# A change to a kernel

A Trainium2 kernel in raw Bass. Each change is traced through the code before it is run; then its result is given, and at the end why.

## The inputs

The reference program's inputs, by name, type and shape:

~~~text
x: float32 [2, 1024, 256]
ctx_1024: float32 [2, 154, 256]
mask_1x1xSxS2_bk1: bool [1, 1, 1024, 154]
L0_xattn_Wq: float32 [256, 1024]
L0_xattn_bq: float32 [1024]
L0_xattn_Wk: float32 [256, 1024]
L0_xattn_bk: float32 [1024]
L0_xattn_Wv: float32 [256, 1024]
L0_xattn_bv: float32 [1024]
L0_xattn_Wo: float32 [1024, 256]
L0_xattn_bo: float32 [256]
L0_ffn_norm_g: float32 [256]
L0_ffn_norm_b: float32 [256]
L0_ffn_slot_g: float32 [256]
L0_ffn_slot_b: float32 [256]
L0_ffn_scale: float32 [1]
L0_ffn_slot_embeds: float32 [16, 64, 256]
L0_ffn_Wg: float32 [16, 256, 512]
L0_ffn_bg: float32 [16, 512]
L0_ffn_Wu: float32 [16, 256, 512]
L0_ffn_bu: float32 [16, 512]
L0_ffn_Wd: float32 [16, 512, 256]
L0_ffn_bd: float32 [16, 256]
~~~

## The kernel

This version passes the check below. Parts that the changes do not touch are left out, as marked.

~~~python
from contextlib import ExitStack
import concourse.bass as bass
from concourse import mybir
P = 128
F32 = mybir.dt.float32
F32R = mybir.dt.float32r
BF16 = mybir.dt.bfloat16
U8 = mybir.dt.uint8
ALU = mybir.AluOpType
ACT = mybir.ActivationFunctionType
AX = mybir.AxisListType.X
EPS = 1e-5
MASKED = -1e30
FAR = 3e38
NS, NT, NA = 3, 2, 3
WK, WV, WQ, WO = range(4)
LOW_DVE = ((WK, 0), (WK, 1), (WQ, 0))
PROLOGUE = [
    ("cT", 0), ("zeros", 0), ("warm", 4), ("zeros", 1), ("split", WK, 0), ("LN", 0), ("cT", 1), ("bk",),
    ("split", WQ, 0), ("K", 0), ("XN", 0), ("warm", 4), ("K", 1), ("xT", 0, 0), ("xT", 0, 1), ("mask",),
    ("split", WK, 1), ("Q", 0, 0), ("K", 2), ("zeros", 3), ("split", WV, 0),
]
EARLY = {
# ... lines 24 to 38 left out
STEP = "R1 S00 S01 PV0 T0 LN R0 PV1 Q0 XN S10 Q1 T2 S11 T1 xT0 Y0 xT1 Y1"
LATER_DVE = {
# ... lines 41 to 44 left out
LATER_ACT = {
# ... lines 46 to 49 left out
LATER_POOL = {
# ... lines 51 to 54 left out
A_LATE = 2
FIRST_LOW_DVE = ((0, 2), (1, 0))
FIRST_AT = {9: [('C', 0)], 10: [('C', 1)], 11: [('C', 2)], 12: [('W', 0, 0)], 13: [('B', 0), ('W', 0, 1)], 14: [('W', 0, 2), ('B', 1), ('W', 1, 2)]}
SLOTS_TAIL = [
    ("sT", 15), ("GU", 0), ("W", 1, 0), ("W", 1, 1),
]
EXPERTS_TAIL = [
    ("HT", 14), ("EO", 13), ("CT", 0, 0), ("HT", 15), ("CT", 0, 1), ("EO", 14), ("EO", 15), ("COa", 0),
]
SLOTS_HEAD = [
    ("H", 0), ("MX", 1, 0), ("H", 1), ("D", 0), ("MX", 1, 1), ("MB", 1, 0),
]
LOGITS_AT = {8: [('MX', 0, 0)], 10: [('MB', 0, 0), ('MX', 0, 1)], 12: [('MB', 0, 1)], 13: [('E', 0)], 14: [('E', 1)], 15: [('E', 2)]}
LATER_SLOTS_ACT = {
    "GU": 3.5, ("E", 0): 4, ("E", 1): 4, ("E", 2): 7, "sT": 2,
}
LATER_SLOTS_DVE = {
    "GU": 3.5, "L": 1, "A": 4, "E": 1, ("C", 2): 0.5,
}
LATER_SLOTS_POOL = {
    "E": 1.5, ("C", 0): 1, ("L", 14): -4, ("L", 13): 0.5, "L": 0.5, ("C", 1): 2, ("E", 8): 3.5,
}
LATER_EXPERTS_ACT = {
    "C": 2, ("EO", 14): -0.5,
}
LATER_EXPERTS_DVE = {
    "HT": -2, "GU": -1, "C": -0.5,
}
STORE_LAG = 3
PASSES = ((0, 0), (1, 0), (0, 1))
LEFT_LAST = ((0, 0), (0, 1), (1, 0))
def attention_schedule(groups, quads):
    steps = groups * quads
    order = []
    for n in range(steps + 2):
        g, q = divmod(n, quads)
        now, nxt, last, before = n < steps, n + 1 < steps, 1 <= n <= steps, n >= 2
        norm, result = q == 1 and g + 1 < groups, q == 1 and g >= 1
        parts = {"Q0": [("Q", n + 1, 0)] * nxt, "Q1": [("Q", n + 1, 1)] * nxt,
                 "S00": [("S", n, 0, 0)] * now, "S01": [("S", n, 0, 1)] * now,
                 "S10": [("S", n, 1, 0)] * now, "S11": [("S", n, 1, 1)] * now,
                 "R0": [("R", n, 0)] * now, "R1": [("R", n - 1, 1)] * last,
                 "T0": [("T", n - 1, 0)] * last, "T1": [("T", n - 1, 1)] * last, "T2": [("T", n - 1, 2)] * last,
                 "PV0": [("PV", n - 2, 0)] * before, "PV1": [("PV", n - 2, 1)] * before,
                 "LN": [("LN", g + 1)] * norm, "XN": [("XN", g + 1)] * norm,
                 "Y0": [("Y", g - 1, 0)] * result, "Y1": [("Y", g - 1, 1)] * result,
                 "xT0": [("xT", g + 1, 0)] * (q == quads - 2 and g + 1 < groups and now),
                 "xT1": [("xT", g + 1, 1)] * (q == quads - 2 and g + 1 < groups and now)}
        for part in STEP.split():
            order += parts[part]
    return order
def part(ev):
    return {"S": lambda: f"S{ev[2]}{ev[3]}", "T": lambda: f"T{ev[2]}", "Q": lambda: f"Q{ev[2]}",
            "PV": lambda: f"PV{ev[2]}", "R": lambda: f"R{ev[2]}", "Y": lambda: f"Y{ev[2]}",
            "xT": lambda: f"xT{ev[2]}"}.get(ev[0], lambda: ev[0])()
def later(order, by):
    at = [i + by.get(ev, by.get(part(ev), by.get(ev[0], 0))) for i, ev in enumerate(order)]
    return [order[i] for i in sorted(range(len(order)), key=lambda i: (at[i], i))]
def in_order(order, *numbers):
    for no in numbers:
        kept = [no[ev] for ev in order if ev in no]
        assert kept == sorted(kept), "an engine's events leave the order of the counts that it raises"
def program(nc, io):
# ... lines 118 to 124 left out
    B, N, D = x.shape
    SK = ctx.shape[1]
    DM = Wq.shape[1]
    DH = 64
    E, SLOTS, _ = slot_embeds.shape
    F = Wg.shape[2]
    KD = D // P
    TILES = B * N // P
    TB = N // P
    GROUPS = TILES // 2
    PAIRS = DM // P
    QUADS = PAIRS // 2
    TAIL = SK - P
    PK = 2 * SK
    T4 = 4 * TAIL
    ES = E * SLOTS
    ST = ES // P
    FT = F // P
    DN = D + 2
    assert D == 2 * P and DM == 1024 and ES == 1024 and F == 512 and B == 2 and T4 <= P
    prologue = list(PROLOGUE)
    attention = []
    for ev in attention_schedule(GROUPS, QUADS):
        attention += EARLY.get(ev, []) + [ev]
    last_q, last_y = attention.index(("Q", GROUPS * QUADS - 1, 1)), attention.index(("Y", GROUPS - 1, 0))
    tail = attention[last_q + 1:last_y]
    for t in range(ST):
        at = (t + 1) * len(tail) // ST
# ... lines 153 to 157 left out
    tail = tail[:N2_AT] + [("N2", 0), ("N2", 1), ("N2", 2)] + tail[N2_AT:] + [("x2T", 0)]
# ... lines 159 to 164 left out
    LAST_K, LAST_V = [[ev for ev in first if ev[0] == kind][-1] for kind in ("K", "V")]
# ... lines 166 to 195 left out
    acc_no, t_no, s_no, high_no, v_no, tail_no = {}, {}, {}, {}, {}, {}
# ... lines 197 to 215 left out
    def sb(stack, name, shape, dt=F32):
        return stack.enter_context(nc.sbuf_tensor(name, shape, dt))
    def halves(stack, name, shape):
        return [sb(stack, name + "_high", shape, F32R), sb(stack, name + "_low", shape, F32R)]
    def weight_halves(stack, name, shape):
        high = sb(stack, name + "_high", shape, F32R)
        at = -(-nc.sbuf_base // 32) * 32
        low = sb(stack, name + "_low", shape, F32R)
        return [high, low, nc.alloc_sbuf_tensor_at(name + "_raw", shape, F32, offset=at)]
    def sem(name):
        return top.enter_context(nc.semaphore(name))
    ident = sb(top, "ident", [P, P])
# ... lines 228 to 241 left out
    att = ExitStack()
    kbd = sb(att, "kbd", [P, B, 2, PAIRS, PK], F32R)
    def small(name, half, at, shape, dt=F32):
        return nc.alloc_sbuf_tensor_at(name, shape, dt, offset=room + 4 * (half * PAIRS * PK + at))
# ... lines 246 to 248 left out
    bv_c = sb(att, "bv_c", [P, PAIRS])
    maskb = sb(att, "maskb", [P, TB, SK], BF16)
    wvo = weight_halves(att, "wvo", [P, 2 * DM])
    wv = [w[:, :].rearrange("p (k n) -> p k n", k=KD) for w in wvo]
    wo = [w[:, :].rearrange("p (k n) -> p k n", k=PAIRS) for w in wvo]
    vm = halves(att, "vm", [P, B, PAIRS, 3 * DH])
    vt = halves(att, "vt", [T4, B, QUADS, 4 * DH])
    xn = sb(att, "xn", [P, 2, D])
    bst = sb(att, "bst", [P, 2, 6])
    bmv = sb(att, "bmv", [P, 2, 2])
    rstd = sb(att, "rstd", [P, 2, 2])
    bst2 = sb(att, "bst2", [P, 6])
    norm2 = sb(att, "norm2", [P, 6, 2])
    nmin = sb(att, "nmin", [P, 2, 2, 2, 2])
    psums = sb(att, "psums", [P, 2, 2, 2, 2])
    prec = sb(att, "prec", [P, 2, 2, 2, 2])
    xT = halves(att, "xT", [P, KD, 2 * P])
    qT = halves(att, "qT", [P, 2, 2, 2 * P])
    expo = sb(att, "expo", [P, 2, 2, 2, 2, SK])
    prob = sb(att, "prob", [P, 2, 2, 4, P])
    prob_t = sb(att, "prob_t", [P, 2, 2, 4, TAIL])
    pro = ExitStack()
    wk = weight_halves(pro, "wk", [P, KD, DM])
    mask_u8 = sb(pro, "mask_u8", [P, TB, SK], U8)
    ctx_main = sb(pro, "ctx_main", [P, B, D])
    ctx_tail = sb(pro, "ctx_tail", [TAIL, B, D])
    cT = halves(pro, "cT", [P, KD, B, SK])
    cT4 = halves(pro, "cT4", [P, KD, B, 4, TAIL])
    v_f = sb(pro, "v_f", [T4, 2, 4 * DH])
    quad_mask = sb(pro, "quad_mask", [T4, 4, DH])
    pro.close()
    loop = ExitStack()
    pT = halves(loop, "pT", [P, 2, 5, 2 * P])
    oT = halves(loop, "oT", [P, PAIRS, 2 * P])
    loop.close()
    att.close()
    ffn = ExitStack()
    sb(ffn, "room", [P, 2 * PAIRS * PK])
    sT = halves(ffn, "sT", [P, KD, E, B, SLOTS])
# ... lines 288 to 304 left out
    at = (ST + 1) * D
# ... lines 306 to 317 left out
    RAW = 6
# ... lines 319 to 321 left out
    BW = 2 * F + D
# ... lines 323 to 340 left out
    ps = top.enter_context(nc.psum_tensor("ps", [P, 8, 512], F32))
    def acc(no):
        return ps[:, NS + NT + no % NA, :]
    def exp_of(n):
        return ps[:, 2 * (n % 2):2 * (n % 2) + 2, :].rearrange("p c (t n) -> p (c t) n", n=P)
# ... lines 346 to 352 left out
    d_out = [sem(f"d_out{i}") for i in range(2)]
    const_pool, const_dve, mask_ready = sem("const_pool"), sem("const_dve"), sem("mask_ready")
    zeros_ready, bk_ready = sem("zeros_ready"), sem("bk_ready")
    acc_full, acc_high, acc_free = sem("acc_full"), sem("acc_high"), sem("acc_free")
    split_high = [sem(f"w{w}_high") for w in ("k", "v", "q", "o")]
    split_low = [sem(f"w{w}_low") for w in ("k", "v", "q", "o")]
    v_high, vt_high, v_low, vm_zeros = sem("v_high"), sem("vt_high"), sem("v_low"), sem("vm_zeros")
    cT4_ready = sem("cT4_ready")
    var_ready, rstd_ready, xn_ready, xbo_ready = sem("var_ready"), sem("rstd_ready"), sem("xn_ready"), sem("xbo_ready")
    s_full, s_min, s_exp = sem("s_full"), sem("s_min"), sem("s_exp")
    recip_ready, norm_ready = sem("recip_ready"), sem("norm_ready")
    t_full, t_high, t_free = sem("t_full"), sem("t_high"), sem("t_free")
    mv2_ready, rstd2_ready = sem("mv2_ready"), sem("rstd2_ready")
    dve_step, pool_step = sem("dve_step"), sem("pool_step")
# ... lines 367 to 377 left out
    ATT_END = acc_no[("Y", GROUPS - 1, 1)] + 1
    SLOTS_END = acc_no[("sT", B * ST - 1)] + 1
    def wait_used(eng, ev):
        eng.wait_ge(acc_free, acc_no[ev] + 1)
    def wait_high(eng, ev):
        eng.wait_ge(acc_high, high_no[ev] + 1)
    def wait_done(eng, ev):
        eng.wait_ge(acc_full, acc_no[ev] + 1)
    def low_made(e, w):
        if e < 2:
            return first_low[e][w], 1
        return (gate_low, up_low, down_low)[w], low_no[e, w]
    def weight_piece(e, w):
        if (e, w) == (E - 1, 2):
            return [w_gu[s][:, E % 2, 0].rearrange("p k n -> p (k n)").rearrange("p (f d) -> p f d", f=FT)
                    for s in range(2)]
        return [(w_gu[s][:, e % 2, w] if w < 2 else w_d[s][:, e % 2]) for s in range(2)]
    def weight_half(i, c):
        parts = [wk, wvo, wkq, wvo][i]
        if parts is wvo:
            parts = [w[:, :].rearrange("p (k n) -> p k n", k=KD) for w in parts]
        return [w[:, :, c * 512:(c + 1) * 512] for w in parts]
    def key_blocks(p, src):
        keys = src[:, 0:B * SK].rearrange("p (b s) -> p b s", b=B)
        return [(slice(0, DH), slice(0, SK), keys[0:DH]), (slice(DH, P), slice(SK, PK), keys[DH:P])]
    def keys_over(eng):
        wait_done(eng, LAST_K)
        eng.wait_ge(mask_ready, 1)
    def values_over(eng):
        wait_done(eng, LAST_V)
        eng.wait_ge(v_low, 2 * B)
    block = top.enter_context(nc.Block())
    @block.sync
    def _(sp):
        sp.dma_start(ctx_main[:], ctx[:, 0:P].rearrange("b p d -> p b d")).then_inc(d_ctx, 16)
        sp.dma_start(ctx_tail[:], ctx[:, P:SK].rearrange("b p d -> p b d")).then_inc(d_ctx, 16)
        weights = [w.rearrange("(k p) n -> p k n", p=P) for w in (Wk, Wv, Wq)]
        def load_half(i, c):
            sp.dma_start(weight_half(i, c)[2], weights[i][:, :, c * 512:(c + 1) * 512]).then_inc(d_w[i][c], 16)
# ... lines 417 to 433 left out
        sp.dma_start(wo[2], Wo.rearrange("(k p) n -> p k n", p=P)).then_inc(d_w[WO][0], 16)
        sp.wait_ge(s_full, s_no[("S", GROUPS // B * QUADS - 1, 1, 1)] + 1)
        sp.dma_start(se[:], slot_embeds.rearrange("(t e) s d -> (e s) t d", e=P // SLOTS)).then_inc(d_se, 16)
        sp.dma_start(sg_b[:], slot_g.unsqueeze(0).to_broadcast([P, D])).then_inc(d_se, 16)
        sp.dma_start(sb_b[:], slot_b.unsqueeze(0).to_broadcast([P, D])).then_inc(d_se, 16)
        sp.dma_start(sc_b[:], scale.unsqueeze(0).to_broadcast([P, 1])).then_inc(d_se, 16)
        l_t = logits_dram.rearrange("(t p) s -> p t s", p=P)
        for i in range(TILES):
# ... lines 442 to 448 left out
        for bias, at in ((bg, 0), (bu, F), (bd, 2 * F)):
# ... lines 450 to 473 left out
    def _(pool):
        steps = [0]
        def link(ins):
            steps[0] += 1
            ins.then_inc(pool_step, 1)
            pool.wait_ge(pool_step, steps[0])
        link(pool.memset(ident[:], 0.0))
        link(pool.affine_select(out=ident[:], in_=ident[:], compare_op=ALU.not_equal, fill=1.0, base=0,
                                pattern=[[-1, P]], channel_multiplier=1))
        pool.tensor_copy(ident16[:], ident[:]).then_inc(const_pool, 1)
        def step(ev):
            if ev[0] == "zeros":
                pairs = slice(2 * ev[1], 2 * ev[1] + 2)
                link(pool.memset(kbd[0:DH, :, :, pairs, SK:PK].rearrange("p b s q k -> p (b s) q k").bitcast(F32), 0.0))
                link(pool.memset(kbd[DH:P, :, :, pairs, 0:SK].rearrange("p b s q k -> p (b s) q k").bitcast(F32), 0.0))
                pool.engine_nop().then_inc(zeros_ready, 1)
                if ev[1] == 1:
                    link(pool.memset(quad_mask[:], 1.0))
                    link(pool.affine_select(out=quad_mask[:], in_=quad_mask[:], compare_op=ALU.is_ge, fill=0.0, base=0,
                                            pattern=[[-TAIL, 4], [0, DH]], channel_multiplier=1))
                    pool.affine_select(out=quad_mask[:], in_=quad_mask[:], compare_op=ALU.is_ge, fill=0.0,
                                       base=TAIL - 1, pattern=[[TAIL, 4], [0, DH]], channel_multiplier=-1)\
                        .then_inc(const_pool, 1)
            elif ev[0] == "split" and ev[1:] not in LOW_DVE:
                _, i, c = ev
                high, low, raw = weight_half(i, c)
                pool.wait_ge(split_high[i], c + 1)
                pool.tensor_tensor(low, raw, high, ALU.subtract).then_inc(split_low[i], 1)
            elif ev[0] == "LN":
                g = ev[1]
# ... lines 504 to 508 left out
            elif ev[0] == "XB" or (ev[0] == "XN" and ev[1]):
# ... lines 510 to 513 left out
                pool.tensor_tensor(x1[:, 2 * g:2 * g + 2], x1[:, 2 * g:2 * g + 2],
                                   bo_b[:].unsqueeze(1).to_broadcast([P, 2, D]), ALU.add).then_inc(xbo_ready, 1)
            elif ev[0] == "R":
                _, n, pp = ev
                pool.wait_ge(recip_ready, 2 * n + pp + 1)
                if n >= 2:
                    pool.wait_ge(t_full, 3 * (n - 2) + 3)
                heads = slice(2 * pp, 2 * pp + 2)
                pool.tensor_tensor(prob[:, n % 2, :, heads, :], expo[:, n % 2, pp, :, :, 0:P],
                                   prec[:, n % 2, pp].unsqueeze(3).to_broadcast([P, 2, 2, P]), ALU.mult)
                pool.tensor_tensor(prob_t[:, n % 2, :, heads, :], expo[:, n % 2, pp, :, :, P:SK],
                                   prec[:, n % 2, pp].unsqueeze(3).to_broadcast([P, 2, 2, TAIL]), ALU.mult)\
                    .then_inc(norm_ready, 1)
            elif ev[0] == "Y" and ev[2] == 1:
                g = ev[1]
                pool.wait_ge(mv2_ready, 2 * g + 2)
                v = mv2[:, 2 * g:2 * g + 2, 1]
# ... lines 531 to 549 left out
            elif ev[0] == "x2T":
                i = ev[1]
                pool.wait_ge(x2_high, i + 1)
                pool.tensor_tensor(x2[1][:, i, 0:D], x2f[:, i % 3], x2[0][:, i, 0:D], ALU.subtract).then_inc(x2_low, 1)
            elif ev[0] == "E":
                n = ev[1]
# ... lines 556 to 567 left out
        def weight_low(e, w):
            i = piece_no[e, w]
            pool.wait_ge(w_high, i + 1)
            high, low = weight_piece(e, w)
            pool.tensor_tensor(low, w_raw[:, i % RAW].rearrange("p (k n) -> p k n", k=KD if w == 0 else FT), high,
                               ALU.subtract).then_inc(low_made(e, w)[0], 1)
        for ev in order_pool + later(logits + slots, LATER_SLOTS_POOL):
            step(ev)
# ... lines 576 to 579 left out
    def _(act):
        def high_half(ev, dst, src, bias=0.0):
            wait_done(act, ev)
            act.activation(dst, src, ACT.Identity, bias=bias).then_inc(acc_high, 1)
        def split_weights(i, c):
            if i != WO or c == 0:
                act.wait_ge(d_w[i][c], 16)
            if i == WO:
                wait_done(act, LAST_V)
            high, _, raw = weight_half(i, c)
            act.activation(high, raw, ACT.Identity, scale=DH ** -0.5 if i == WK else 1.0).then_inc(split_high[i], 1)
        def weights_high(e, w):
            i = piece_no[e, w]
            act.wait_ge(d_raw[i % RAW], 16 * (i // RAW + 1))
            if e >= 2:
                act.wait_ge(gu_full, e - (w < 2)) if w < 2 or e == E - 1 else wait_done(act, ("EO", e - 2))
            else:
                wait_done(act, ("D", (B * ST - 3 if w == 2 else ST - 1) if e == 0 else B * ST - (2 if w == 2 else 1)))
            act.copy(weight_piece(e, w)[0],
                     w_raw[:, i % RAW].rearrange("p (k n) -> p k n", k=KD if w < 2 else FT)).then_inc(w_high, 1)
        def step(ev):
            no = acc_no.get(ev)
# ... lines 602 to 611 left out
                    ins = act.activation(kbd[at, :, 0, p, cols], src, ACT.Identity, bias=bk_c[at, p:p + 1])
                ins.then_inc(acc_high, 1)
            elif ev[0] == "V":
                _, b, c, t = ev
                if t == 0:
                    wait_done(act, ev)
                    act.copy(vm[0][:, b, 4 * c:4 * c + 4, :].rearrange("p q (a d) -> p q a d", a=3)[:, :, 0:3:2],
                             acc(no).rearrange("p (q a d) -> p q a d", q=4, a=2)).then_inc(v_high, 1)
            elif ev[0] == "VH":
                _, b, c = ev
                wait_used(act, ("V", b, c, 1))
                act.copy(vt[0][:, b, 2 * c:2 * c + 2, :], v_f[:]).then_inc(vt_high, 1)
            elif ev[0] == "xT":
                high_half(ev, xT[0][:, ev[2]], acc(no)[:, 0:2 * P])
            elif ev[0] == "Q":
                _, n, pp = ev
                p = 2 * (n % QUADS) + pp
                if n == 0:
# ... lines 630 to 640 left out
            elif ev[0] == "T":
                _, n, t = ev
                k = t_no[ev]
                act.wait_ge(t_full, k + 1)
                if n == 0:
                    keys_over(act)
                if n >= 2:
                    wait_done(act, ("PV", n - 2, 1))
                rows, tiles = (P, 2) if t < 2 else (T4, 1)
                act.copy(pT[0][0:rows, n % 2, 2 * t:2 * t + tiles],
                         ps[0:rows, NS + k % NT, 0:tiles * 2 * P].rearrange("p (t n) -> p t n", t=tiles))\
                    .then_inc(t_high, 1)
            elif ev[0] == "PV":
                _, n, pp = ev
                p = 2 * (n % QUADS) + pp
                if n == 0:
                    values_over(act)
                high_half(ev, oT[0][:, p], acc(no)[:, 0:2 * P], bv_c[:, p:p + 1])
# ... lines 659 to 661 left out
            elif ev[0] == "x2T":
                i = ev[1]
                high_half(ev, x2T[0][:, i % 2], acc(no)[:, 0:2 * P].rearrange("p (k s) -> p k s", k=KD))
                if i == 0:
                    act.wait_ge(acc_free, ATT_END)
                act.copy(x2[0][:, i, 0:D], x2f[:, i % 3]).then_inc(x2_high, 1)
            elif ev[0] == "L":
                i = ev[1]
                act.wait_ge(l_full, i + 1)
                for c in range(2):
                    act.copy(lsb[:, i, c * 512:(c + 1) * 512], ps[:, 2 * (i % 2) + c, :]).then_inc(l_ready, 1)
            elif ev[0] == "E":
                n = ev[1]
# ... lines 675 to 680 left out
            elif ev[0] == "H":
# ... lines 682 to 688 left out
                act.wait_ge(d_exp, n + 1)
                act.copy(disp[0][n % 3], exp_of(n)).then_inc(d_high, 1)
            elif ev[0] == "sT":
                b, t = divmod(ev[1], ST)
# ... lines 693 to 699 left out
            elif ev == ("B", 1):
                act.wait_ge(d_bias, 48)
                act.wait_ge(const_dve, 3)
                act.copy(b_row[0:E], b_raw[:]).then_inc(b_high, 1)
            elif ev[0] == "GU":
                e = ev[1]
                act.wait_ge(gu_full, e + 1)
                if e >= 1:
                    act.wait_ge(hid_ready, e)
                act.activation(gate[:], ps[:, 2 * (e % 2), :], ACT.Gelu).then_inc(gate_ready, 1)
                if e + 2 < E:
                    weights_high(e + 2, 0)
# ... lines 712 to 746 left out
    def _(dve):
        steps = [0]
        def link(ins):
            steps[0] += 1
            ins.then_inc(dve_step, 1)
            dve.wait_ge(dve_step, steps[0])
        def low_half(ev, dst, src, high, bias=None):
            dve.wait_ge(acc_high, high_no[ev] + 1)
            if bias is None:
                dve.tensor_tensor(dst, src, high, ALU.subtract).then_inc(acc_free, 1)
            else:
                dve.scalar_tensor_tensor(out=dst, in0=src, scalar=bias, in1=high, op0=ALU.add, op1=ALU.subtract)\
                    .then_inc(acc_free, 1)
# ... lines 760 to 762 left out
        def weight_low(e, w):
            i = piece_no[e, w]
            high, low = weight_piece(e, w)
            dve.wait_ge(w_high, i + 1)
            dve.tensor_tensor(low, w_raw[:, i % RAW].rearrange("p (k n) -> p k n", k=KD if w < 2 else FT), high,
                              ALU.subtract).then_inc(low_made(e, w)[0], 1)
        for s in range(2):
            dve.memset(vm[s][:].rearrange("p b q (a d) -> p (b q) a d", a=3)[:, :, 1].bitcast(F32), 0.0)\
                .then_inc(vm_zeros, 1)
        def step(ev):
            no = acc_no.get(ev)
            if ev[0] == "cT":
                k = ev[1]
                low_half(ev, cT[1][:, k], acc(no)[:, 0:B * SK].rearrange("p (b s) -> p b s", b=B), cT[0][:, k])
            elif ev[0] == "cT4":
                wait_used(dve, ("cT", KD - 1))
                for s in range(2):
                    for kk in range(KD):
                        ins = dve.tensor_copy(cT4[s][:, kk],
                                              cT[s][:, kk, :, P:SK].unsqueeze(2).to_broadcast([P, B, 4, TAIL]))
                ins.then_inc(cT4_ready, 1)
            elif ev[0] == "split" and ev[1:] in LOW_DVE:
                _, i, c = ev
                high, low, raw = weight_half(i, c)
                dve.wait_ge(split_high[i], c + 1)
                if i == WK:
                    dve.scalar_tensor_tensor(out=low, in0=raw, scalar=DH ** -0.5, in1=high, op0=ALU.mult,
                                             op1=ALU.subtract).then_inc(split_low[i], 1)
                else:
                    dve.tensor_tensor(low, raw, high, ALU.subtract).then_inc(split_low[i], 1)
            elif ev[0] == "bk":
                dve.wait_ge(d_bk, 16)
                dve.tensor_scalar(bk_c[:], bk_c[:], DH ** -0.5, None, ALU.mult).then_inc(bk_ready, 1)
            elif ev[0] == "mask":
                dve.wait_ge(d_mask, 16)
                dve.tensor_scalar(maskb[:], mask_u8[:], MASKED, None, ALU.mult).then_inc(mask_ready, 1)
            elif ev[0] == "K":
                p = ev[1]
# ... lines 801 to 804 left out
                    ins = dve.scalar_tensor_tensor(out=kbd[at, :, 1, p, cols], in0=src, scalar=bk_c[at, p:p + 1],
                                                   in1=kbd[at, :, 0, p, cols], op0=ALU.add, op1=ALU.subtract)
                ins.then_inc(acc_free, 1)
            elif ev[0] == "V":
                _, b, c, t = ev
                if t == 0:
                    src = acc(no).rearrange("p (q a d) -> p q a d", q=4, a=2)
                    view = [v[:, b, 4 * c:4 * c + 4, :].rearrange("p q (a d) -> p q a d", a=3)[:, :, 0:3:2] for v in vm]
                    dve.wait_ge(v_high, v_no[ev] + 1)
                    dve.tensor_tensor(view[1], src, view[0], ALU.subtract).then_inc(acc_free, 1)
                else:
                    wait_done(dve, ev)
                    if tail_no[ev]:
                        dve.wait_ge(v_low, tail_no[ev])
                    else:
                        dve.wait_ge(const_pool, 2)
                    dve.tensor_tensor(v_f[:], acc(no)[0:T4, :].rearrange("p (q n) -> p q n", q=2),
                                      quad_mask[:].rearrange("p a d -> p (a d)").unsqueeze(1).to_broadcast([T4, 2, 4 * DH]),
                                      ALU.mult).then_inc(acc_free, 1)
            elif ev[0] == "VL":
                _, b, c = ev
                tail = ("V", b, c, 1)
                wait_used(dve, tail)
                dve.wait_ge(vt_high, tail_no[tail] + 1)
                dve.tensor_tensor(vt[1][:, b, 2 * c:2 * c + 2, :], v_f[:], vt[0][:, b, 2 * c:2 * c + 2, :],
                                  ALU.subtract).then_inc(v_low, 1)
            elif ev[0] == "LN":
                g = ev[1]
                dve.wait_ge(d_x_rest if g else d_x, 16)
                for j in range(2):
                    ins = dve.bn_stats(bst[:, j], x1[:, 2 * g + j])
                link(ins)
# ... lines 837 to 871 left out
            elif ev[0] == "R":
                _, n, pp = ev
                dve.wait_ge(s_exp, s_no[("S", n, pp, 1)] + 1)
                if n >= 2:
                    dve.wait_ge(norm_ready, 2 * (n - 2) + pp + 1)
                dve.reciprocal(prec[:, n % 2, pp], psums[:, n % 2, pp]).then_inc(recip_ready, 1)
            elif ev[0] == "T":
                _, n, t = ev
                k = t_no[ev]
                dve.wait_ge(t_high, k + 1)
                if n == 0:
                    keys_over(dve)
                rows, tiles = (P, 2) if t < 2 else (T4, 1)
                dve.tensor_tensor(pT[1][0:rows, n % 2, 2 * t:2 * t + tiles],
                                  ps[0:rows, NS + k % NT, 0:tiles * 2 * P].rearrange("p (t n) -> p t n", t=tiles),
                                  pT[0][0:rows, n % 2, 2 * t:2 * t + tiles], ALU.subtract).then_inc(t_free, 1)
            elif ev[0] == "PV":
                _, n, pp = ev
                p = 2 * (n % QUADS) + pp
                if n == 0:
                    values_over(dve)
                low_half(ev, oT[1][:, p], acc(no)[:, 0:2 * P], oT[0][:, p], bv_c[:, p:p + 1])
# ... lines 894 to 916 left out
            elif ev[0] == "SB":
# ... lines 918 to 922 left out
                dve.scalar_tensor_tensor(out=se[:, t], in0=se[:, t], scalar=srs[:, 1, t:t + 1], in1=sb_b[:],
                                         op0=ALU.mult, op1=ALU.add).then_inc(se_ready, 1)
            elif ev[0] == "seT":
                t = ev[1]
# ... lines 927 to 929 left out
            elif ev[0] == "N2":
# ... lines 931 to 936 left out
                dve.tensor_scalar(x2f[:, i % 3], x1[:, i], mv2[:, i, 0:1], rstd2[:, i:i + 1],
                                  ALU.subtract, ALU.mult).then_inc(x2_centered, 1)
            elif ev[0] == "x2T":
                i = ev[1]
# ... lines 941 to 1038 left out
            elif ev[0] == "CT":
# ... lines 1040 to 1043 left out
                dve.tensor_tensor(combT[1][at].rearrange("p t n -> p (t n)"), ps[:, k % 4, :],
                                  combT[0][at].rearrange("p t n -> p (t n)"), ALU.subtract).then_inc(ct_low, 1)
            elif ev[0] == "CO":
                i = ev[1]
# ... lines 1048 to 1052 left out
                dve.scalar_tensor_tensor(out=outb[:, i % 2], in0=acc(no)[:, 0:D], scalar=crec[:, i:i + 1],
                                         in1=x1[:, i], op0=ALU.mult, op1=ALU.add).then_inc(out_ready, 1)
                dve.wait_ge(out_ready, i + 1)
                dve.engine_nop().then_inc(acc_free, 1)
        for ev in order_dve + later(logits + slots, LATER_SLOTS_DVE):
            step(ev)
# ... lines 1059 to 1061 left out
    def _(pe):
        def bank(ev):
            no = acc_no[ev]
            if no >= NA:
                pe.wait_ge(acc_free, no - NA + 1)
            return acc(no)
        pe.wait_ge(const_pool, 1)
        def combine_over(dst, i, parts, first, last):
            pe.wait_ge(ct_low, 2 * i + 2)
            wait_used(pe, ("EO", E - 1 if last else E - 3))
            for r, (s, m) in enumerate(PASSES):
                for t in parts:
                    ins = pe.matmul(dst[:, 0:D], combT[s][:, i % 2, t], eo[m][:, i // TB, t],
                                    start=(first and r == 0 and t == parts[0]), stop=(last and r == 2 and t == ST - 1))
            return ins
        def step(ev):
# ... lines 1078 to 1081 left out
            elif ev[0] == "cT":
                dst = bank(ev)
                k = ev[1]
                if k == 0:
                    pe.wait_ge(d_ctx, 32)
                for b in range(B):
                    pe.transpose(dst[:, b * SK:b * SK + P], ctx_main[:, b, k * P:(k + 1) * P], ident[:])
                    ins = pe.transpose(dst[:, b * SK + P:(b + 1) * SK], ctx_tail[:, b, k * P:(k + 1) * P],
                                       ident[0:TAIL, 0:TAIL])
                ins.then_inc(acc_full, 1)
            elif ev[0] == "K":
                p = ev[1]
                dst = bank(ev)
                if p == 0:
                    wait_used(pe, ("cT", KD - 1))
                pe.wait_ge(split_low[WK], 1 + p // 4)
                for n, (s, m) in enumerate(PASSES):
# ... lines 1099 to 1103 left out
            elif ev[0] == "V":
                _, b, c, t = ev
                dst = bank(ev)
                pe.wait_ge(split_high[WV], 1 + c)
                if t == 1:
                    pe.wait_ge(cT4_ready, 1)
                rows = P if t == 0 else T4
                for n, (s, m) in enumerate(PASSES):
                    if m == 1:
                        pe.wait_ge(split_low[WV], 1 + c)
                    for k in range(KD):
                        lhs = cT[s][:, k, b, 0:P] if t == 0 else cT4[s][:, k, b].rearrange("p a t -> p (a t)")
                        ins = pe.matmul(dst[0:rows, :], lhs, wv[m][:, k, c * F:(c + 1) * F],
                                        start=(n == 0 and k == 0), stop=(n == 2 and k == KD - 1))
                ins.then_inc(acc_full, 1)
            elif ev[0] == "xT":
                _, g, k = ev
                dst = bank(ev)
# ... lines 1122 to 1140 left out
            elif ev[0] == "S":
# ... lines 1142 to 1148 left out
                if s_i >= NS:
                    pe.wait_ge(s_min, s_i - NS + 1)
                wait_high(pe, ("Q", n, pp))
                dst = ps[:, s_i % NS, 0:PK]
# ... lines 1153 to 1158 left out
            elif ev[0] == "T":
                _, n, t = ev
                k = t_no[ev]
                if k >= NT:
                    pe.wait_ge(t_free, k - NT + 1)
                pe.wait_ge(norm_ready, 2 * n + 1 + (t > 0))
                for j in range(2):
                    if t < 2:
                        for h in range(2):
                            ins = pe.transpose(ps[:, NS + k % NT, (2 * h + j) * P:(2 * h + j + 1) * P],
                                               prob[:, n % 2, j, 2 * t + h, 0:P], ident[:])
                    else:
                        ins = pe.transpose(ps[0:T4, NS + k % NT, j * P:(j + 1) * P],
                                           prob_t[:, n % 2, j].rearrange("p h k -> p (h k)"), ident[:])
                ins.then_inc(t_full, 1)
            elif ev[0] == "PV":
                _, n, pp = ev
                g, q = divmod(n, QUADS)
                b, p = 2 * g // TB, 2 * q + pp
                dst = bank(ev)
                both = max(t_no["T", n, pp], t_no["T", n, 2]) + 1
                pe.wait_ge(t_high, both)
                if n == 0:
                    pe.wait_ge(v_low, 2 * B)
                    pe.wait_ge(vm_zeros, 2)
                    wait_used(pe, LAST_V)
                for r, (s, m) in enumerate(PASSES):
                    if m == 1:
                        pe.wait_ge(t_free, both)
                    for h in range(2):
                        pe.matmul(dst[:, 0:2 * P], vm[s][:, b, p, h * DH:h * DH + P], pT[m][:, n % 2, 2 * pp + h],
                                  start=(r == 0 and h == 0), stop=False)
                    ins = pe.matmul(dst[:, 0:2 * P], vt[s][:, b, q, pp * P:(pp + 1) * P], pT[m][0:T4, n % 2, 4],
                                    start=False, stop=(r == 2))
                ins.then_inc(acc_full, 1)
            elif ev[0] == "Y":
                _, g, j = ev
                dst = bank(ev)
                for p in range(PAIRS):
                    if p >= PAIRS - 2:
                        wait_high(pe, ("PV", QUADS * g + QUADS - 1, p - PAIRS + 2))
                    if g == 0 and p == 0:
                        pe.wait_ge(split_low[WO], 2)
                    for r, (s, m) in enumerate(LEFT_LAST):
                        if s == 1 and p >= PAIRS - 2:
                            wait_used(pe, ("PV", QUADS * g + QUADS - 1, p - PAIRS + 2))
                        ins = pe.matmul(dst[:, 0:D], oT[s][:, p, j * P:(j + 1) * P], wo[m][:, p],
                                        start=(p == 0 and r == 0), stop=(p == PAIRS - 1 and r == 2))
# ... lines 1207 to 1221 left out
            elif ev[0] == "L":
# ... lines 1223 to 1226 left out
                elif i == 0:
                    pe.wait_ge(s_min, len(s_no))
                    pe.wait_ge(t_free, len(t_no))
                    wait_used(pe, ("seT", ST - 1))
                for c in range(2):
# ... lines 1232 to 1337 left out
_INS = ['x', 'ctx_1024', 'mask_1x1xSxS2_bk1', 'L0_xattn_Wq', 'L0_xattn_bq', 'L0_xattn_Wk', 'L0_xattn_bk',
# ... lines 1339 to 1341 left out
def kernel(**inputs):
# ... lines 1343 to 1348 left out
    for name in _INS:
        a = _np.ascontiguousarray(inputs[name])
        arrays[f"in_{name}_dram"] = a
        io[name] = nc.dram_tensor(f"in_{name}_dram", a.shape, _mybir.dt.from_np(a.dtype), kind="ExternalInput").ap()
    shape = inputs["x"].shape
    slots = inputs["L0_ffn_slot_embeds"].shape
    io["out"] = nc.dram_tensor("out_0_dram", shape, _mybir.dt.float32, kind="ExternalOutput").ap()
    io["logits"] = nc.dram_tensor("logits_dram", (shape[0] * shape[1], slots[0] * slots[1]),
# ... lines 1357 to 1361 left out
~~~

## The check

Each version is built for the chip and then run in the instruction-level simulator with its race detector on. The run must end, and the outputs must be finite and agree with the reference within bounds. A version can fail by a data race, a semaphore race, a deadlock, NaN or inf, wrong values, a read of memory that it has not written, or a refusal by the build. The simulator fills memory that was never written with NaN and refuses most reads of bytes that still belong to an earlier tile. The race detector takes semaphore waits and drains, with what follows from them, as order. Queue order serves between TensorE's matmuls and transposes, except in the row-tile case below; on another engine it does not order a compute instruction's write after an earlier compute instruction's read, whatever the distance. It also counts as data races, when nothing orders them, two engines on one PSUM bank and 32-partition quadrant, reads included; two matmuls from different row tiles of one tiling mode into one bank and quadrant; and two Pool instructions in which different Q7 cores both read or both write the same 16 partitions, the cores being counted from each operand's start partition. A wait on an engine's compute instruction covers its earlier compute instructions. Most reads of SBUF or PSUM bytes last written under another tensor's name are refused, padding included.

## Change 1, to the kernel above

~~~diff
--- before.py
+++ after.py
@@ -134,14 +134,15 @@
     GROUPS = TILES // 2
     PAIRS = DM // P
     QUADS = PAIRS // 2
-    TAIL = SK - P
+    TAIL = P // 4
+    MAIN = SK - TAIL
+    REST = SK - P
     PK = 2 * SK
-    T4 = 4 * TAIL
     ES = E * SLOTS
     ST = ES // P
     FT = F // P
     DN = D + 2
-    assert D == 2 * P and DM == 1024 and ES == 1024 and F == 512 and B == 2 and T4 <= P
+    assert D == 2 * P and DM == 1024 and ES == 1024 and F == 512 and B == 2 and TAIL <= SK <= P + TAIL
     prologue = list(PROLOGUE)
     attention = []
     for ev in attention_schedule(GROUPS, QUADS):
@@ -252,7 +253,8 @@
     wv = [w[:, :].rearrange("p (k n) -> p k n", k=KD) for w in wvo]
     wo = [w[:, :].rearrange("p (k n) -> p k n", k=PAIRS) for w in wvo]
     vm = halves(att, "vm", [P, B, PAIRS, 3 * DH])
-    vt = halves(att, "vt", [T4, B, QUADS, 4 * DH])
+    vt_high = sb(att, "vt_high", [P, B, QUADS, 4 * DH], F32R)
+    vt_low = sb(att, "vt_low", [P, B, QUADS, 4 * DH], F32R)
     xn = sb(att, "xn", [P, 2, D])
     bst = sb(att, "bst", [P, 2, 6])
     bmv = sb(att, "bmv", [P, 2, 2])
@@ -265,20 +267,21 @@
     xT = halves(att, "xT", [P, KD, 2 * P])
     qT = halves(att, "qT", [P, 2, 2, 2 * P])
     expo = sb(att, "expo", [P, 2, 2, 2, 2, SK])
-    prob = sb(att, "prob", [P, 2, 2, 4, P])
+    prob = sb(att, "prob", [P, 2, 2, 4, MAIN])
     prob_t = sb(att, "prob_t", [P, 2, 2, 4, TAIL])
     pro = ExitStack()
     wk = weight_halves(pro, "wk", [P, KD, DM])
     mask_u8 = sb(pro, "mask_u8", [P, TB, SK], U8)
     ctx_main = sb(pro, "ctx_main", [P, B, D])
-    ctx_tail = sb(pro, "ctx_tail", [TAIL, B, D])
+    ctx_tail = sb(pro, "ctx_tail", [REST, B, D])
     cT = halves(pro, "cT", [P, KD, B, SK])
     cT4 = halves(pro, "cT4", [P, KD, B, 4, TAIL])
-    v_f = sb(pro, "v_f", [T4, 2, 4 * DH])
-    quad_mask = sb(pro, "quad_mask", [T4, 4, DH])
+    v_f = sb(pro, "v_f", [P, 2, 4 * DH])
+    quad_mask = sb(pro, "quad_mask", [P, 4, DH])
     pro.close()
     loop = ExitStack()
-    pT = halves(loop, "pT", [P, 2, 5, 2 * P])
+    pT = halves(loop, "pT", [P, 2, 4, 2 * P])
+    pTt = sb(loop, "pT_tail", [P, 2, 2, 2 * P], F32R)
     oT = halves(loop, "oT", [P, PAIRS, 2 * P])
     loop.close()
     att.close()
@@ -356,7 +359,7 @@
     acc_full, acc_high, acc_free = sem("acc_full"), sem("acc_high"), sem("acc_free")
     split_high = [sem(f"w{w}_high") for w in ("k", "v", "q", "o")]
     split_low = [sem(f"w{w}_low") for w in ("k", "v", "q", "o")]
-    v_high, vt_high, v_low, vm_zeros = sem("v_high"), sem("vt_high"), sem("v_low"), sem("vm_zeros")
+    v_high, vt_rounded, v_low, v_zeros = sem("v_high"), sem("vt_rounded"), sem("v_low"), sem("v_zeros")
     cT4_ready = sem("cT4_ready")
     var_ready, rstd_ready, xn_ready, xbo_ready = sem("var_ready"), sem("rstd_ready"), sem("xn_ready"), sem("xbo_ready")
     s_full, s_min, s_exp = sem("s_full"), sem("s_min"), sem("s_exp")
@@ -488,12 +491,10 @@
                 link(pool.memset(kbd[DH:P, :, :, pairs, 0:SK].rearrange("p b s q k -> p (b s) q k").bitcast(F32), 0.0))
                 pool.engine_nop().then_inc(zeros_ready, 1)
                 if ev[1] == 1:
-                    link(pool.memset(quad_mask[:], 1.0))
-                    link(pool.affine_select(out=quad_mask[:], in_=quad_mask[:], compare_op=ALU.is_ge, fill=0.0, base=0,
-                                            pattern=[[-TAIL, 4], [0, DH]], channel_multiplier=1))
-                    pool.affine_select(out=quad_mask[:], in_=quad_mask[:], compare_op=ALU.is_ge, fill=0.0,
-                                       base=TAIL - 1, pattern=[[TAIL, 4], [0, DH]], channel_multiplier=-1)\
-                        .then_inc(const_pool, 1)
+                    link(pool.memset(quad_mask[:], 0.0))
+                    for a in range(4):
+                        link(pool.memset(quad_mask[a * TAIL:(a + 1) * TAIL, a % 2::2, :], 1.0))
+                    pool.engine_nop().then_inc(const_pool, 1)
             elif ev[0] == "split" and ev[1:] not in LOW_DVE:
                 _, i, c = ev
                 high, low, raw = weight_half(i, c)
@@ -519,9 +520,9 @@
                 if n >= 2:
                     pool.wait_ge(t_full, 3 * (n - 2) + 3)
                 heads = slice(2 * pp, 2 * pp + 2)
-                pool.tensor_tensor(prob[:, n % 2, :, heads, :], expo[:, n % 2, pp, :, :, 0:P],
-                                   prec[:, n % 2, pp].unsqueeze(3).to_broadcast([P, 2, 2, P]), ALU.mult)
-                pool.tensor_tensor(prob_t[:, n % 2, :, heads, :], expo[:, n % 2, pp, :, :, P:SK],
+                pool.tensor_tensor(prob[:, n % 2, :, heads, :], expo[:, n % 2, pp, :, :, 0:MAIN],
+                                   prec[:, n % 2, pp].unsqueeze(3).to_broadcast([P, 2, 2, MAIN]), ALU.mult)
+                pool.tensor_tensor(prob_t[:, n % 2, :, heads, :], expo[:, n % 2, pp, :, :, MAIN:SK],
                                    prec[:, n % 2, pp].unsqueeze(3).to_broadcast([P, 2, 2, TAIL]), ALU.mult)\
                     .then_inc(norm_ready, 1)
             elif ev[0] == "Y" and ev[2] == 1:
@@ -615,12 +616,12 @@
                 _, b, c, t = ev
                 if t == 0:
                     wait_done(act, ev)
-                    act.copy(vm[0][:, b, 4 * c:4 * c + 4, :].rearrange("p q (a d) -> p q a d", a=3)[:, :, 0:3:2],
-                             acc(no).rearrange("p (q a d) -> p q a d", q=4, a=2)).then_inc(v_high, 1)
+                    act.copy(vm[0][0:MAIN, b, 4 * c:4 * c + 4, :].rearrange("p q (a d) -> p q a d", a=3)[:, :, 0:3:2],
+                             acc(no)[0:MAIN].rearrange("p (q a d) -> p q a d", q=4, a=2)).then_inc(v_high, 1)
             elif ev[0] == "VH":
                 _, b, c = ev
                 wait_used(act, ("V", b, c, 1))
-                act.copy(vt[0][:, b, 2 * c:2 * c + 2, :], v_f[:]).then_inc(vt_high, 1)
+                act.copy(vt_high[:, b, 2 * c:2 * c + 2, :], v_f[:]).then_inc(vt_rounded, 1)
             elif ev[0] == "xT":
                 high_half(ev, xT[0][:, ev[2]], acc(no)[:, 0:2 * P])
             elif ev[0] == "Q":
@@ -646,10 +647,14 @@
                     keys_over(act)
                 if n >= 2:
                     wait_done(act, ("PV", n - 2, 1))
-                rows, tiles = (P, 2) if t < 2 else (T4, 1)
-                act.copy(pT[0][0:rows, n % 2, 2 * t:2 * t + tiles],
-                         ps[0:rows, NS + k % NT, 0:tiles * 2 * P].rearrange("p (t n) -> p t n", t=tiles))\
-                    .then_inc(t_high, 1)
+                src = ps[:, NS + k % NT, :].rearrange("p (t n) -> p t n", t=2)
+                if t < 2:
+                    ins = act.copy(pT[0][0:MAIN, n % 2, 2 * t:2 * t + 2], src[0:MAIN])
+                else:
+                    for pp in range(2):
+                        own = slice(64 * pp, 64 * pp + 64)
+                        ins = act.copy(pTt[own, n % 2, pp], src[own, 0])
+                ins.then_inc(t_high, 1)
             elif ev[0] == "PV":
                 _, n, pp = ev
                 p = 2 * (n % QUADS) + pp
@@ -768,7 +773,10 @@
                               ALU.subtract).then_inc(low_made(e, w)[0], 1)
         for s in range(2):
             dve.memset(vm[s][:].rearrange("p b q (a d) -> p (b q) a d", a=3)[:, :, 1].bitcast(F32), 0.0)\
-                .then_inc(vm_zeros, 1)
+                .then_inc(v_zeros, 1)
+        for pp in range(2):
+            dve.memset(vt_low[64 - 64 * pp:P - 64 * pp, :, :, pp * P:(pp + 1) * P].rearrange("p b q n -> p (b q) n")
+                       .bitcast(F32), 0.0).then_inc(v_zeros, 1)
         def step(ev):
             no = acc_no.get(ev)
             if ev[0] == "cT":
@@ -779,7 +787,7 @@
                 for s in range(2):
                     for kk in range(KD):
                         ins = dve.tensor_copy(cT4[s][:, kk],
-                                              cT[s][:, kk, :, P:SK].unsqueeze(2).to_broadcast([P, B, 4, TAIL]))
+                                              cT[s][:, kk, :, MAIN:SK].unsqueeze(2).to_broadcast([P, B, 4, TAIL]))
                 ins.then_inc(cT4_ready, 1)
             elif ev[0] == "split" and ev[1:] in LOW_DVE:
                 _, i, c = ev
@@ -808,8 +816,8 @@
             elif ev[0] == "V":
                 _, b, c, t = ev
                 if t == 0:
-                    src = acc(no).rearrange("p (q a d) -> p q a d", q=4, a=2)
-                    view = [v[:, b, 4 * c:4 * c + 4, :].rearrange("p q (a d) -> p q a d", a=3)[:, :, 0:3:2] for v in vm]
+                    src = acc(no)[0:MAIN].rearrange("p (q a d) -> p q a d", q=4, a=2)
+                    view = [v[0:MAIN, b, 4 * c:4 * c + 4, :].rearrange("p q (a d) -> p q a d", a=3)[:, :, 0:3:2] for v in vm]
                     dve.wait_ge(v_high, v_no[ev] + 1)
                     dve.tensor_tensor(view[1], src, view[0], ALU.subtract).then_inc(acc_free, 1)
                 else:
@@ -818,16 +826,19 @@
                         dve.wait_ge(v_low, tail_no[ev])
                     else:
                         dve.wait_ge(const_pool, 2)
-                    dve.tensor_tensor(v_f[:], acc(no)[0:T4, :].rearrange("p (q n) -> p q n", q=2),
-                                      quad_mask[:].rearrange("p a d -> p (a d)").unsqueeze(1).to_broadcast([T4, 2, 4 * DH]),
+                    dve.tensor_tensor(v_f[:], acc(no).rearrange("p (q n) -> p q n", q=2),
+                                      quad_mask[:].rearrange("p a d -> p (a d)").unsqueeze(1).to_broadcast([P, 2, 4 * DH]),
                                       ALU.mult).then_inc(acc_free, 1)
             elif ev[0] == "VL":
                 _, b, c = ev
                 tail = ("V", b, c, 1)
                 wait_used(dve, tail)
-                dve.wait_ge(vt_high, tail_no[tail] + 1)
-                dve.tensor_tensor(vt[1][:, b, 2 * c:2 * c + 2, :], v_f[:], vt[0][:, b, 2 * c:2 * c + 2, :],
-                                  ALU.subtract).then_inc(v_low, 1)
+                dve.wait_ge(vt_rounded, tail_no[tail] + 1)
+                for pp in range(2):
+                    own, cols = slice(64 * pp, 64 * pp + 64), slice(pp * P, (pp + 1) * P)
+                    ins = dve.tensor_tensor(vt_low[own, b, 2 * c:2 * c + 2, cols], v_f[own, :, cols],
+                                            vt_high[own, b, 2 * c:2 * c + 2, cols], ALU.subtract)
+                ins.then_inc(v_low, 1)
             elif ev[0] == "LN":
                 g = ev[1]
                 dve.wait_ge(d_x_rest if g else d_x, 16)
@@ -881,10 +892,15 @@
                 dve.wait_ge(t_high, k + 1)
                 if n == 0:
                     keys_over(dve)
-                rows, tiles = (P, 2) if t < 2 else (T4, 1)
-                dve.tensor_tensor(pT[1][0:rows, n % 2, 2 * t:2 * t + tiles],
-                                  ps[0:rows, NS + k % NT, 0:tiles * 2 * P].rearrange("p (t n) -> p t n", t=tiles),
-                                  pT[0][0:rows, n % 2, 2 * t:2 * t + tiles], ALU.subtract).then_inc(t_free, 1)
+                src = ps[:, NS + k % NT, :].rearrange("p (t n) -> p t n", t=2)
+                if t < 2:
+                    tiles = (slice(0, MAIN), n % 2, slice(2 * t, 2 * t + 2))
+                    ins = dve.tensor_tensor(pT[1][tiles], src[0:MAIN], pT[0][tiles], ALU.subtract)
+                else:
+                    for pp in range(2):
+                        own, other = slice(64 * pp, 64 * pp + 64), slice(64 - 64 * pp, P - 64 * pp)
+                        ins = dve.tensor_tensor(pTt[other, n % 2, pp], src[own, 0], pTt[own, n % 2, pp], ALU.subtract)
+                ins.then_inc(t_free, 1)
             elif ev[0] == "PV":
                 _, n, pp = ev
                 p = 2 * (n % QUADS) + pp
@@ -1087,7 +1103,7 @@
                 for b in range(B):
                     pe.transpose(dst[:, b * SK:b * SK + P], ctx_main[:, b, k * P:(k + 1) * P], ident[:])
                     ins = pe.transpose(dst[:, b * SK + P:(b + 1) * SK], ctx_tail[:, b, k * P:(k + 1) * P],
-                                       ident[0:TAIL, 0:TAIL])
+                                       ident[0:REST, 0:REST])
                 ins.then_inc(acc_full, 1)
             elif ev[0] == "K":
                 p = ev[1]
@@ -1107,12 +1123,12 @@
                 pe.wait_ge(split_high[WV], 1 + c)
                 if t == 1:
                     pe.wait_ge(cT4_ready, 1)
-                rows = P if t == 0 else T4
+                rows = MAIN if t == 0 else P
                 for n, (s, m) in enumerate(PASSES):
                     if m == 1:
                         pe.wait_ge(split_low[WV], 1 + c)
                     for k in range(KD):
-                        lhs = cT[s][:, k, b, 0:P] if t == 0 else cT4[s][:, k, b].rearrange("p a t -> p (a t)")
+                        lhs = cT[s][:, k, b, 0:MAIN] if t == 0 else cT4[s][:, k, b].rearrange("p a t -> p (a t)")
                         ins = pe.matmul(dst[0:rows, :], lhs, wv[m][:, k, c * F:(c + 1) * F],
                                         start=(n == 0 and k == 0), stop=(n == 2 and k == KD - 1))
                 ins.then_inc(acc_full, 1)
@@ -1165,10 +1181,10 @@
                 for j in range(2):
                     if t < 2:
                         for h in range(2):
-                            ins = pe.transpose(ps[:, NS + k % NT, (2 * h + j) * P:(2 * h + j + 1) * P],
-                                               prob[:, n % 2, j, 2 * t + h, 0:P], ident[:])
+                            ins = pe.transpose(ps[0:MAIN, NS + k % NT, (2 * h + j) * P:(2 * h + j + 1) * P],
+                                               prob[:, n % 2, j, 2 * t + h], ident[:])
                     else:
-                        ins = pe.transpose(ps[0:T4, NS + k % NT, j * P:(j + 1) * P],
+                        ins = pe.transpose(ps[:, NS + k % NT, j * P:(j + 1) * P],
                                            prob_t[:, n % 2, j].rearrange("p h k -> p (h k)"), ident[:])
                 ins.then_inc(t_full, 1)
             elif ev[0] == "PV":
@@ -1176,20 +1192,21 @@
                 g, q = divmod(n, QUADS)
                 b, p = 2 * g // TB, 2 * q + pp
                 dst = bank(ev)
-                both = max(t_no["T", n, pp], t_no["T", n, 2]) + 1
-                pe.wait_ge(t_high, both)
+                pe.wait_ge(t_high, t_no["T", n, pp] + 1)
                 if n == 0:
                     pe.wait_ge(v_low, 2 * B)
-                    pe.wait_ge(vm_zeros, 2)
+                    pe.wait_ge(v_zeros, 4)
                     wait_used(pe, LAST_V)
                 for r, (s, m) in enumerate(PASSES):
                     if m == 1:
-                        pe.wait_ge(t_free, both)
+                        pe.wait_ge(t_free, t_no["T", n, pp] + 1)
                     for h in range(2):
-                        pe.matmul(dst[:, 0:2 * P], vm[s][:, b, p, h * DH:h * DH + P], pT[m][:, n % 2, 2 * pp + h],
-                                  start=(r == 0 and h == 0), stop=False)
-                    ins = pe.matmul(dst[:, 0:2 * P], vt[s][:, b, q, pp * P:(pp + 1) * P], pT[m][0:T4, n % 2, 4],
-                                    start=False, stop=(r == 2))
+                        pe.matmul(dst[:, 0:2 * P], vm[s][0:MAIN, b, p, h * DH:h * DH + P],
+                                  pT[m][0:MAIN, n % 2, 2 * pp + h], start=(r == 0 and h == 0), stop=False)
+                pe.wait_ge(t_free, t_no["T", n, 2] + 1)
+                for v in (vt_high, vt_low):
+                    ins = pe.matmul(dst[:, 0:2 * P], v[:, b, q, pp * P:(pp + 1) * P], pTt[:, n % 2, pp],
+                                    start=False, stop=(v is vt_low))
                 ins.then_inc(acc_full, 1)
             elif ev[0] == "Y":
                 _, g, j = ev
~~~

### Trace

1. The hunks, in order.
   - Constants: `TAIL = P // 4` = 32, `MAIN = SK - 32`, `REST = SK - 128`. `T4` is gone and the assert becomes 32 <= SK <= 160.
   - `vt` becomes `vt_high` and `vt_low`, each with 128 partitions.
   - `prob` has width MAIN and `prob_t` has width 32. `ctx_tail` has REST rows. `v_f` and `quad_mask` have 128 rows.
   - `pT` drops from 5 tiles to 4, and a new `pTt` is `[P, 2, 2, 2 * P]`.
   - Semaphores `vt_high` and `vm_zeros` become `vt_rounded` and `v_zeros`.
   - Pool: `quad_mask` is built by memsets, and R splits at MAIN.
   - ACT: V, VH and T change.
   - DVE: two new memsets on `vt_low`. cT4, V, VL and T change.
   - PE: cT identity size, V rows, T transposes, and PV with its tail part and waits.

2. Sizes. The old assert `T4 <= P` gives SK - 128 <= 32, so the new assert holds for the same input. SK is `ctx.shape[1]`, 154 by the inputs (MAIN 122, REST 26). `ctx[:, P:SK]` still fills REST rows, and `ident[0:REST, 0:REST]` matches.

3. Space. `prob` plus `prob_t` is 16·(MAIN+32)·4 = 16·SK·4 bytes, as before. `pT` was 2·2560·4 = 20480 bytes; now it is 2·2048·4 = 16384 plus `pTt` at 4096, again 20480. `oT` therefore starts where it did. `cT4` grows by 384 bytes per half, inside the prologue stack. That stack ends near 33 KB, under the loop stack's 36864. Nothing outgrows its place.

4. Is the algebra of the packed tail right? The T2 transpose of `prob_t[:, n % 2, j]` gives row 32·h + key for head h. Heads 0 and 1 are on rows 0–63, heads 2 and 3 on 64–127. ACT writes the rounded values to `pTt[own, n % 2, pp]`: pp 0 on rows 0–63, pp 1 on 64–127. DVE writes the remainder to `pTt[other, n % 2, pp]`, so head 0's remainder lands on rows 64–95 and head 2's on rows 0–31. `vt_high` must then carry head 0 on rows 0–31 and 64–95. `quad_mask[a * TAIL:(a + 1) * TAIL, a % 2::2, :]` gives a=0 heads 0,2; a=1 heads 1,3; a=2 heads 0,2; a=3 heads 1,3. `cT4` holds the 32 tail keys in all four groups. For pp=0, columns 0–127 are heads 0 and 1, so rows 64–95 select head 0 against head 0's remainder. For pp=1, rows 0–31 select head 2. The first tail matmul thus yields high·high plus high·remainder.

5. The second tail matmul uses `vt_low`. VL writes `vt_low[own, ..., cols]`, and the new memset zeroes `vt_low[64 - 64 * pp:P - 64 * pp, :, :, pp * P:(pp + 1) * P]`. For pp=0 that is rows 64–127, columns 0–127; for pp=1, rows 0–63, columns 128–255. Together with VL every byte is written, without overlap. The product is low·high, the second term of `PASSES`. The sum has the same three terms as before.

6. Are keys counted once? The main part takes `cT[...0:MAIN]` and `expo[..., 0:MAIN]`; the tail takes `MAIN:SK` in both. Rows MAIN–127 of `vm` and `pT` are unwritten in part, but PV reads `vm[s][0:MAIN...]` and `pT[m][0:MAIN...]`. T for t<2 writes `ps[0:MAIN,...]`, and ACT and DVE read `src[0:MAIN]`. V for t=0 writes `dst[0:MAIN]` and is read at `acc(no)[0:MAIN]`. No unwritten byte is read.

7. Pool's mask. Each memset goes through `link`, which waits on `pool_step`, so the zero fill precedes each block of ones and the cores cannot meet, although operands start at 32, 64 and 96. The nop after the last wait raises `const_pool` to 2, which DVE awaits with `dve.wait_ge(const_pool, 2)` before reading the mask. The skill's GPSIMD page asks for a semaphore wait between Pool instructions whose cores meet; that is what `link` gives.

8. T counts. For n=0 the order in `STEP` is T0, T2, T1, so their numbers are 0, 1, 2. ACT's two tail copies raise `t_high` once, on the last. DVE waits `t_high >= k+1`, which covers both copies, reads `src[own, 0]` and `pTt[own]`, and raises `t_free` once, on the second subtraction. PE reuses the bank after `t_free >= k - NT + 1`. One count per event remains, and ACT and DVE are ordered on the bank.

9. PV waits: was something lost with `both`? For pp=0, n=0: `t_high >= 1`, `t_free >= 1` before the low pass, then `t_free >= 2` before `pTt`. `t_free` 2 follows DVE's `t_high >= 2`, so ACT's high rows are covered too. For pp=1: 3, 3, then 2. In a middle step n=5: T0 is 15, T2 16, T1 17; pp=0 waits 16, 16, 17. In the last n the same pattern holds. All of a step's T events precede its PV, which comes two steps later, so no cycle is added. The group starts at r=0, h=0 and stops only on `v is vt_low`, in one bank.

10. Reuse of `pTt`. At n>=2 ACT waits `wait_done(act, ("PV", n - 2, 1))`, after both PVs of n-2 have read slot n % 2. DVE's write to the other rows follows `t_high`, hence that wait. ACT and DVE write disjoint rows for each pp.

11. Does `pTt` at n=0 strike live prologue data? It begins 16384 bytes into the region, just past both 8192-byte halves of `wk`, so it lies over `mask_u8` and `ctx_main`, for n=1 also `ctx_tail`. Both writers run `keys_over` at n=0: `mask_ready >= 1` follows the DVE read of `mask_u8`, and LAST_K on `acc_full` follows the cT transposes on PE. The raw `wk` bytes belong to `split`, consumed before K by `split_low`. `oT` still relies on `values_over`.

12. V tail. DVE writes `v_f` over 128 rows from `acc(no)`, which V t=1 wrote with rows = P. ACT waits `acc_free`, copies to `vt_high` and raises `vt_rounded`; VL waits for it and raises `v_low` on its second piece. The next `v_f` write waits `v_low`, which covers ACT's read as well. PV at n=0 waits `v_low >= 4` and `v_zeros >= 4`: two `vm` memsets plus two `vt_low` ones. Ordered.

13. Legality. New partition slices start at 0, 32, 64 or 96, with 64 rows only at 0 or 64. The T subtraction takes one PSUM and one SBUF input, both starting at `own`, and writes at `other`; by the skill's VectorE page a differing output quadrant only makes an instruction held, and VL's two SBUF inputs share a quadrant. `pTt`, `vt_high` and VL's part of `vt_low` are written as F32R; the zeros come through `.bitcast(F32)`, as for `vm`. Pool touches no PSUM.

14. Left-out lines (K, S and parts of the schedule) cannot be checked for `TAIL` or `T4`. The riskiest new access is PE's read of `pTt`, with two writers shifted by 64 rows; `pe.wait_ge(t_free, t_no["T", n, 2] + 1)` closes it. No fault has been found, so the forecast is a pass, the remaining doubt lying in the builder's view of the partition-shifted subtraction.

Verdict before the run: it passes the check (chance of passing: 87 in 100).

### Result

The version passed the check.

## Why change 1 passed

A near version failed with a data race:

~~~text
RaceCondition: Serialization hazard (Pool instruction with Q7 core 0 writing SBUF partitions 32-47 then Pool instruction with Q7 core 2 writing SBUF partitions 32-47): the earlier instruction is Pool instruction #17 and engine Pool is only synchronized with Pool instructions through #15 when the current instruction issues; two Q7 cores both reading, or both writing, the same 16 SBUF partitions at the same time can corrupt data and hang the Pool engine (seen on trn2 hardware). Make the Pool engine wait for the earlier instruction's completion before it issues the current one.
Earlier instruction:
[cut]
~~~

From that version to this one:

~~~diff
--- before.py
+++ after.py
@@ -494,6 +494,6 @@
                     link(pool.memset(quad_mask[:], 0.0))
                     for a in range(4):
-                        ins = pool.memset(quad_mask[a * TAIL:(a + 1) * TAIL, a % 2::2, :], 1.0)
-                    ins.then_inc(const_pool, 1)
+                        link(pool.memset(quad_mask[a * TAIL:(a + 1) * TAIL, a % 2::2, :], 1.0))
+                    pool.engine_nop().then_inc(const_pool, 1)
             elif ev[0] == "split" and ev[1:] not in LOW_DVE:
                 _, i, c = ev
~~~

The easiest place to break is the Pool mask. By the check's rule, a Pool compute instruction's cores are counted from its operand's start partition. So `quad_mask[a * TAIL:(a + 1) * TAIL, a % 2::2, :]` at a=1 starts at 32 and core 0 writes 32-47, while an operand starting at 0 gives 32-47 to core 2. The check forbids two cores writing the same 16 partitions unordered.

`link(pool.memset(quad_mask[a * TAIL:(a + 1) * TAIL, a % 2::2, :], 1.0))` makes Pool wait on `pool_step` after every block, so all four finish before any later Pool instruction issues.

The near version linked only the zero fill and raised `const_pool` after the last block, which Pool itself never awaited. Its message fits: synchronized through #15, likely the zero fill; #17 likely the a=1 block, with core 0 on 32-47. The four blocks do not overlap one another, so the later writer is likely a following Pool instruction that covers all partitions from 0; the message's text is cut and does not name it.

The rest holds: PV reads `pTt` after `pe.wait_ge(t_free, t_no["T", n, 2] + 1)`, and `v_zeros` counts four memsets.

On a chip. No chip run of this version is shown, and a pass in the simulator leaves that open.

The trace in hindsight. The forecast was right. Step 7 decided it: it names `link` and the starts 32, 64 and 96. It orders the zero fill before the blocks, but does not say that the waits also order the blocks before a later Pool instruction that writes 32-47 from start partition 0, which the near run shows to be needed.

One support in step 7 is false: "asks for a semaphore wait between Pool instructions whose cores meet". The skill's GPSIMD page asks it for a read of partitions that a different core wrote; the write against write rule comes from the check and the message.

The recounted `t_high`, `t_free`, `v_low` and `v_zeros` values hold. Step 3's "near 33 KB" and step 11's overlay follow from the printed shapes, SK = 154 and TB = 8. Step 13 misreads the skill's VectorE page in "a differing output quadrant only makes an instruction held": that page compares an output's start quadrant with that of the last output into the same memory, not with the instruction's own inputs. The result settles step 14's doubt about the partition-shifted subtraction, for the build and simulator only.

To carry over. When a Pool operation is split into pieces that start at nonzero partitions, check that Pool waits for each piece before any later Pool instruction that writes those partitions from another start, since the cores are counted from each operand's start.
